# A change to a kernel

A Trainium2 kernel in raw Bass. Each change is traced through the code before it is run; then its result is given, and at the end why.

## The inputs

From the reference program:

~~~python
kernel_name = 'mk_gnn_resnorm_d2_gnn_r8_c1e341'
~~~

The reference program's inputs, by name, type and shape:

~~~text
x: float32 [6250, 256]
src: int32 [106250]
dst: int32 [106250]
edge_type_16: int32 [106250]
L0_gnn_relvectors: float32 [16, 256]
L0_gnn_w_ih: float32 [768, 256]
L0_gnn_w_hh: float32 [768, 256]
L0_gnn_b_ih: float32 [768]
L0_gnn_b_hh: float32 [768]
L1_gnn_W: float32 [256, 256]
~~~

## The kernel

This version passes the check below. Parts that the changes do not touch are left out, as marked.

~~~python
from contextlib import ExitStack
import concourse.bass as bass
from concourse import mybir
F32, BF16, F16, I32 = mybir.dt.float32, mybir.dt.bfloat16, mybir.dt.float16, mybir.dt.int32
ALU, ACT = mybir.AluOpType, mybir.ActivationFunctionType
AX_X = mybir.AxisListType.X
N, D, E, R = 6250, 256, 106250, 16
P = 128
NT = -(-N // P)
LAST = N - (NT - 1) * P
B = NT + 1
C = 832
# ... lines 13 to 16 left out
H = 8
NG = C // H
J = NG + NT - 1
S = 4
SC = 2 * H
KC = -(-C // P)
KROWS = [min(P, C - k * P) for k in range(KC)]
W0 = D + R
RS = W0 + R
FG = 7
U = 4
FIRST = 2 * U
BD = 30
BEFORE = 12
G3 = 3 * D
CH = 4
G = C // CH
H1 = 4
S1 = 4
NG1 = G // H1
J1 = NG1 + NT - 1
SUB = 16
RND = C // SUB
PB = 8
NB = G // PB
LOOPED = NB // U * U
THIRDS = NB // U
EARLY = (NT - 1) // U * U - 2 * U
ACT_TILES = 5 * FG
BANKS1 = (0, 1, 3, 4)
# ... lines 47 to 57 stand in the diff
    def value(self):
        return self.base + self.k
    def add(self, ins):
        ins.then_inc(self.sem, 1)
        self.k += 1
    def enter(self, i, per):
        self.first, self.per = self.value(), per
        self.base, self.k = i * per + self.first, 0
    def leave(self, trips):
        assert self.k == self.per, self.k
        self.base, self.k = self.first + trips * self.per, 0
def build(nc, x, src, dst, etype, rel, w_ih, w_hh, b_ih, b_hh, w1, out, table0, gdram, xpd):
    ctx = ExitStack()
    with ctx:
        def sb(name, shape, dt=F32):
            return ctx.enter_context(nc.sbuf_tensor(name, shape, dt))
        def sem(name):
            return ctx.enter_context(nc.semaphore(name))
        ps = ctx.enter_context(nc.psum_tensor("ps", [P, 8, 512], F32))
        iota = sb("iota", [P, IO])
        iota_p = sb("iota_p", [P, CH])
        ones_16 = sb("ones_16", [P, P], F16)
        ident = sb("ident", [P, P])
        ones = sb("ones", [P, P])
        neg_half = sb("neg_half", [P, NT])
        zero_bf = sb("zero_bf", [P, P], BF16)
        sums1 = sb("sums1", [P, B * D])
        taken = [0]
# ... lines 86 to 105 left out
        end_a = taken[0]
# ... lines 107 to 109 left out
        begin_b = taken[0]
# ... lines 111 to 113 left out
        end_b = taken[0]
        before = early(P)
        before_16 = early(P, dt=F16)
        xT = early(D)
        dump = early(SUB // 2, B)
# ... lines 119 to 124 stand in the diff
                size = 1
                for d in shape:
# ... lines 127 to 138 left out
        first = again(begin_b, end_b)
# ... lines 140 to 143 left out
        second = again(0, 3 * C)
# ... lines 145 to 151 left out
        g0, g1, cum, off, dif, sq = (planned(CH, B) for _ in range(6))
        past1 = planned(CH, J1)
        colrep1 = planned(CH, P)
        node_t1 = planned(CH * J1)
        grp1 = planned(CH * J1)
        grp_m1 = planned(CH * J1)
        permuted = again(0, end_a)
        def perm_buffers(part):
            return [(part(PB, P, dt=F16), part(PB, G, dt=F16), part(PB, P, dt=F16), part(PB, P, dt=F16))
# ... lines 161 to 166 stand in the diff
        b32 = sb("b32", [P, C])
        m16 = sb("m16", [P, C], F16)
        n16 = sb("n16", [P, C], F16)
        n_end = sb("n_end", [P, CH])
        m_end = sb("m_end", [P, CH])
        marks_n = sb("marks_n", [P, 2, G], F16)
        marks_m = sb("marks_m", [P, P], F16)
        col1 = sb("col1", [P, 3, CH])
        upto1 = sb("upto1", [P, CH])
# ... lines 176 to 178 left out
        deg_rs = sb("deg_rs", [P, NT])
# ... lines 180 to 188 left out
        steps_v = (steps_i[0:1, 0:(J + 2) * 5], steps_i[32:33, :])
        steps0 = steps_v[0].rearrange("p (j w) -> p j w", w=5)
        steps1 = steps_v[1].rearrange("p (j w) -> p j w", w=2)
        free_i, free1_i = steps_i[64:65, 0:P], steps_i[64:65, P:P + CH * NG1]
        node_p1 = sb("node_p1", [P, CH * J1 + 4])
        tkey = sb("tkey", [P, C])
# ... lines 195 to 197 left out
        sums0 = sb("sums0", [P, B * W0])
        wT = sb("wT", [P, 2, 2, G3])
        w1T = sb("w1T", [P, 2, D])
# ... lines 201 to 203 left out
        bias = sb("bias", [P, 4 * D])
        xt = sb("xt", [P, 2, D])
        at1 = [S1 * H1 * D]
        def late(*shape, dt=F32):
            size = 1
            for d in shape:
                size *= d
            words = size * (4 if dt in (F32, I32) else 2) // 4
            view = rows[:, at1[0]:at1[0] + words]
            at1[0] += words
            assert at1[0] <= (S * H + 1) * RS - R
            view = view if dt == F32 else view.bitcast(dt)
# ... lines 216 to 236 stand in the diff
            return [sem(f"{name}{n}") for n in range(2)]
        s_const, s_zero, s_pad, s_edges = sem("s_const"), sem("s_zero"), sem("s_pad"), sem("s_edges")
        s_w, s_brow = sem("s_w"), sem("s_brow")
        s_v = sem("s_v")
        s_sort = sem("s_sort")
        s_ones = sem("s_ones")
        s_wtr, s_wcp, s_bias_mm, s_bias = sem("s_wtr"), sem("s_wcp"), sem("s_bias_mm"), sem("s_bias")
        s_flag_in, s_flag_mm, s_flag, s_nat = sem("s_flag_in"), sem("s_flag_mm"), sem("s_flag"), sem("s_nat")
        s_cnt, s_cnt_mm, s_pos, s_stage = (sem(n) for n in ("s_cnt", "s_cnt_mm", "s_pos", "s_stage"))
        s_pay0, s_sign0, s_cnt_un, s_cnt_un_mm = sem("s_pay0"), sem("s_sign0"), sem("s_cnt_un"), sem("s_cnt_un_mm")
# ... lines 247 to 253 stand in the diff
        s_marks, s_marks_mm = sem("s_marks"), sem("s_marks_mm")
        s_grp, s_free = map(per_layer, ("s_grp", "s_free"))
        s_upto, s_upto_mm = sem("s_upto"), sem("s_upto_mm")
        s_chunk, s_past, s_plan_mm, s_plan_rd = sem("s_chunk"), sem("s_past"), sem("s_plan_mm"), sem("s_plan_rd")
        s_exp = sem("s_exp")
        s_rows = [sem(f"s_rows{k}") for k in range(S * H)]
# ... lines 260 to 272 stand in the diff
                    for c in range(2):
# ... lines 274 to 279 left out
        def _(sp):
# ... lines 281 to 303 left out
            def groups(n, table, count, ring, h, steps):
# ... lines 305 to 307 left out
                with sp.Fori(0, count // ring - 1) as i:
                    for s in range(ring):
                        done = sp.value_load(table[0:1, bass.ds(i * ring + s, 1)], min_val=1, max_val=steps)
                        sp.wait_ge(s_mm[n], done)
                        sp.sem_inc(s_free[n], 1)
                        arrived(n, i + (s + 2) // ring, (s + 2) % ring, h)
# ... lines 314 to 342 stand in the diff
                             sums1[0:rws, bass.ds(t * D, tiles * D)].rearrange("p (s d) -> p s d", d=D)
                             ).then_inc(s_ost, 16)
            with sp.Fori(0, ACT_TILES // FG) as i:
                sp.wait_ge(s_o, i * FG + FG)
                put(i * FG, FG, P)
            sp.wait_ge(s_od, FG)
            put(ACT_TILES, FG, P)
# ... lines 350 to 356 stand in the diff
            Q = nc.gpsimd
            Q.memset(src_i, PAD_KEY).then_inc(s_pad, 1)
            Q.memset(dst_i, PAD_KEY).then_inc(s_pad, 1)
            Q.memset(next_i, PAD_KEY).then_inc(s_pad, 1)
# ... lines 361 to 416 left out
            def gather(n, source, ring, h, stride, known):
# ... lines 418 to 427 left out
                with pool.Fori(0, C // width // 2) as i:
                    for p in range(2):
                        pool.wait_ge(s_ids[n], i * 2 + (p + 1))
                        for s in range(ring):
# ... lines 432 to 435 left out
                            for k in range(h):
                                at = (s * h + k) * stride
                                pool.indirect_dma_start(
                                    rows[:, at:at + D], None, source,
# ... lines 440 to 452 stand in the diff
                Q.tensor_tensor(rs_all[:, a:z], ve_all[:, a:z], neg_half[:, 0:z - a], ALU.pow).then_inc(s_root, 1)
                pool.wait_ge(s_root, q + 1)
                Q.tensor_tensor(mean_all[:, a:z], mean_all[:, a:z], rs_all[:, a:z], ALU.mult).then_inc(s_shift, 1)
        @block.vector
        def _(dve):
# ... lines 458 to 460 left out
            def note(ins):
                order[0].add(ins)
            def settle():
                dve.wait_ge(order[0].sem, order[0].value())
            def step(ins):
                note(ins)
                settle()
# ... lines 468 to 563 left out
            def one_hot(out_ap, keys, count, width):
                return V.tensor_tensor(
                    out_ap, ps[:, 6, 0:width].rearrange("p (a v) -> p a v", a=1).to_broadcast([P, count, width]),
                    keys.rearrange("p (k a) -> p k a", a=1).to_broadcast([P, count, width]), ALU.is_equal)
            def hots(j, h, tiles, load=None):
# ... lines 569 to 579 left out
                V.tensor_tensor(
                    rows[:, bass.ds(dest, H * RS)].rearrange("p (k w) -> p k w", w=RS)[:, :, 0:R],
                    ps[:, 6, 0:R].rearrange("p (a v) -> p a v", a=1).to_broadcast([P, H, R]),
# ... lines 583 to 593 stand in the diff
                        hots(j, j, tiles_of(j))
                before_loop = own.value()
                with dve.Fori(first // U, last // U) as i:
                    if noted:
                        own.base, own.k = (i - first // U) * noted + before_loop, 0
                    tiles = tiles_of(i * U + 2)
                    for u in range(U):
                        j, h = i * U + u, u % 2
                        if task:
                            task(i - first // U, u)
# ... lines 604 to 615 stand in the diff
                    assert own.k == noted
                    own.base, own.k = before_loop + (last - first) // U * noted, 0
            def walk_second(first, last, body, task=None, done=None):
# ... lines 619 to 676 left out
            def counting(r, h):
# ... lines 678 to 689 stand in the diff
                                   ps[:, 4:6, 0:SUB // 2 * B]))
# ... lines 691 to 723 left out
            def plan_second():
# ... lines 725 to 744 left out
                dve.sem_inc(s_past, 1)
                floor_of(n_end[0:NT, :], col1[0:NT, 2, :], P)
                step(V.scalar_tensor_tensor(m_end[0:NT, :], n_end[0:NT, :], -float(P), col1[0:NT, 2, :],
                                            ALU.mult, ALU.add))
# ... lines 749 to 759 stand in the diff
                step(V.reduce_sum(upto1[0:NG1, :], past1[0:NG1], axis=AX_X))
# ... lines 761 to 763 left out
                                            ALU.mult, ALU.add))
# ... lines 765 to 780 stand in the diff
                        q = u // every
                        slot = bufs[q % 2]
                        at = i * per + (g * NB + first + q)
                        dve.wait_ge(s_pp, at + 1)
                        one_hot(slot[0], m16[:, bass.ds(at * PB, PB)], PB, P).then_inc(s_pm, 1)
                        one_hot(slot[1], n16[:, bass.ds(at * PB, PB)], PB, G).then_inc(s_pm, 1)
                return task
# ... lines 788 to 794 left out
            def extract(g, scratch):
                part = slice(g * G, (g + 1) * G)
# ... lines 797 to 807 stand in the diff
                dve.sem_inc(s_tix, G // (S1 * H1) + (1 if g == CH - 1 else 0))
            def gates(t, k):
                dve.wait_ge(s_gi, t + 1)
                dve.wait_ge(s_gx[k], (t - k) * 16 + 32)
                V.tensor_tensor(gate[:, k, :], ps[:, 3, :], xpl[:, k, 0:2 * D], ALU.add).then_inc(s_sum_rz, 1)
                V.tensor_tensor(tA, ps[:, 4, 0:D], bias[:, 2 * D:3 * D], ALU.add).then_inc(s_sum_n, 1)
            def candidate(t, k):
                dve.wait_ge(s_rz, t + 1)
# ... lines 816 to 847 stand in the diff
                                            ALU.mult, ALU.add))
# ... lines 849 to 967 left out
            dve.wait_ge(s_xps[0], (NT - 1) * 8 + 32)
            dve.wait_ge(s_xps[1], (NT - 1) * 8 + 16)
# ... lines 970 to 997 stand in the diff
                    walk_second(at, at + NG1, U)
                    walk_second(at + NG1, at + NG1 + EARLY, 5 * U, done=0)
# ... lines 1000 to 1006 stand in the diff
                walk_second(at + U, at + 2 * U, U)
# ... lines 1008 to 1021 left out
        def _(act):
# ... lines 1023 to 1086 left out
            def values(at, slot):
                act.wait_ge(s_pm, at * 2 + 2)
                for dest, numbers in ((slot[2], a32), (slot[3], b32)):
# ... lines 1090 to 1105 stand in the diff
                    act.wait_ge(s_gi, t)
                A.copy(redT, ps[:, 2, 0:D]).then_inc(s_redT, 1)
            def open_gates(t, k):
                act.wait_ge(s_sum_rz, t + 2)
                A.activation(gate[:, k, :], gate[:, k, :], ACT.Tanh, scale=0.5).then_inc(s_rz, 1)
            def tanh_of(t):
                act.wait_ge(s_t2, t + 1)
                A.activation(nn, tA, ACT.Tanh).then_inc(s_n, 1)
            def node_over(t):
# ... lines 1115 to 1153 stand in the diff
                        values(i * 2 + (g * NB + p), perm1[p])
            act.wait_ge(s_shift, 1)
            with act.Fori(0, ACT_TILES // FG) as i:
                for s in range(FG):
                    part = sums1[:, bass.ds(i * (FG * D) + s * D, D)]
# ... lines 1159 to 1161 left out
        def _(pe):
# ... lines 1163 to 1212 left out
            def walk(first, last, beside=None):
                with pe.Fori(first // U, last // U) as i:
                    for u in range(U):
                        walk_step(0, W0, i * U + u, u)
                        if beside:
                            beside(i - first // U, u)
            def walk_second(first, last, body, beside=None):
                with pe.Fori(0, (last - first) // body) as i:
                    for u in range(body):
                        walk_step(1, D, i * body + (first + u), u)
                        if beside:
                            beside(i, u)
# ... lines 1225 to 1280 left out
            def batch(at, slot):
                pe.wait_ge(s_pv, at * (2 * PB) + 2 * PB)
                for k in range(PB):
                    for w in range(2):
                        last = M.matmul(ps[:, 7, w * G:(w + 1) * G], slot[2 + w][:, k, :], slot[1][:, k, :],
                                        start=False, stop=False)
                last.then_inc(s_pp, 1)
            def begin_chunk(g):
                if g:
                    pe.wait_ge(s_ext, g)
                clear(7, 2 * G)
# ... lines 1292 to 1309 stand in the diff
                last.then_inc(s_rt, 1)
            def inputs(t):
                pe.wait_ge(s_redT, t + 1)
                pe.wait_ge(s_sum_rz, t + 1)
                pe.wait_ge(s_sum_n, t + 1)
                for c in range(2):
                    M.matmul(ps[:, 3, :], redT[:, c * P:c * P + P], wT[:, 0, c, 0:2 * D], start=(c == 0), stop=(c == 1))
                for c in range(2):
# ... lines 1318 to 1345 stand in the diff
            plan()
# ... lines 1347 to 1366 left out
            at += RND - XP - U
# ... lines 1368 to 1409 stand in the diff
                    walk_second(at, at + J1, 5 * U)
# ... lines 1411 to 1444 left out
~~~

## The check

Each version is built for the chip and then run in the instruction-level simulator with its race detector on. The run must end, and the outputs must be finite and agree with the reference within bounds. A version can fail by a data race, a semaphore race, a deadlock, NaN or inf, wrong values, a read of memory that it has not written, or a refusal by the build. The simulator fills memory that was never written with NaN and refuses most reads of bytes that still belong to an earlier tile. The race detector takes semaphore waits and drains, with what follows from them, as order. Queue order serves between TensorE's matmuls and transposes, except in the row-tile case below; on another engine it does not order a compute instruction's write after an earlier compute instruction's read, whatever the distance. It also counts as data races, when nothing orders them, two engines on one PSUM bank and 32-partition quadrant, reads included; two matmuls from different row tiles of one tiling mode into one bank and quadrant; and two Pool instructions in which different Q7 cores both read or both write the same 16 partitions, the cores being counted from each operand's start partition. A wait on an engine's compute instruction covers its earlier compute instructions. Most reads of SBUF or PSUM bytes last written under another tensor's name are refused, padding included.

## Change 1, to the kernel above

~~~diff
--- before.py
+++ after.py
@@ -47,11 +47,19 @@
 XB = RND // U * 2
 XP = (NT - 1 - XB) // 2 * U
 IO = max(J, G)
+WIN = FIRST + 2 * RND
+OWN_A = 19
+OWN_B = 1 + -(-(NT - 1 - OWN_A) // FG)
+W8 = 2 * U
+LAST_ROOTS = ((40, 4), (44, 2), (46, 2), (48, 1))
+LAST_NODES = {40: (36,), 41: (37,), 42: (38,), 43: (39,), 44: (40,), 45: (41, 42), 46: (43, 44), 47: (45,), 48: (46,),
+              49: (47, 48)}
+GUESS = 0x5f3759df
 MAGIC = 1.5 * 2.0 ** 23
 EPS = 1e-5
-assert NG1 + NT - 1 == J1 and ACT_TILES <= EARLY and S == S1 == U and NB - THIRDS * U == 2 and (J1 - (3 * THIRDS + 2) * U) % (5 * U) == 0 and NT % 2 == 1 and NT % FG == 0 and NG % (2 * S) == 0 and C % (2 * SC) == 0 and J % U == 0 and J1 % U == 0
+assert NG1 + NT - 1 == J1 and ACT_TILES <= EARLY and S == S1 == U and NB - THIRDS * U == 2 and WIN + 2 * U + 4 * W8 == J and 2 + 4 * 6 == NB and WIN % U == 0 and (J1 - (3 * THIRDS + 2) * U) % (5 * U) == 0 and NT % 2 == 1 and NT % FG == 0 and NG % (2 * S) == 0 and C % (2 * SC) == 0 and J % U == 0 and J1 % U == 0
 assert C * P >= E and C % (S * H) == 0 and RND % U == 0 and SUB % CH == 0 and NG1 % S1 == 0 and G % PB == 0
-assert FIRST + 2 * RND + LOOPED <= J and B * SUB <= 1024
+assert NG + NT - 1 + 6 < WIN + NT and B * SUB <= 1024
 class Count:
     def __init__(self, sem):
         self.sem, self.base, self.k = sem, 0, 0
@@ -119,6 +127,7 @@
         ttyp = early(C, dt=BF16)
         past_by = early(B)
         signs0 = early(B - BD + 1)
+        assert end_b + 2 * W0 + D <= taken[0] - (B - BD + 1) - B - C // 2 and end_a + 2 * G3 + 3 * D + 64 <= begin_b
         def again(first, last):
             at = [first]
             def part(*shape, dt=F32):
@@ -161,6 +170,18 @@
                     for _ in range(2)]
         perm0 = perm_buffers(permuted)
         xp = again(end_a, end_a + 2 * C)(2, G3)
+        beside = again(end_a, end_b)
+        xpl = beside(2, G3)
+        tA, nn, dy = beside(D), beside(D), beside(D)
+        st, mv = beside(6), beside(U, 2)
+        var4, half4, sq4, root4 = (beside(U) for _ in range(4))
+        beside = again(begin_b, end_b)
+        gate = beside(2, 2 * D)
+        ycT, yc, g_out = beside(D), beside(U, D), beside(2, D)
+        beside = again(end_b, end_b + 2 * W0 + D)
+        red, redT = beside(2, W0), beside(D)
+        cnT = again(taken[0], B * D)(P)[0:R, :]
+        deg_half, deg_sq, deg_root = (again(begin_b + 64 * k, begin_b + 64 * k + NT)(NT) for k in range(3))
         stage_i = sb("stage_i", [P, 2, SC], I32)
         stage_v = sb("stage_v", [P, 2, SC, 2])
         a32 = sb("a32", [P, C])
@@ -216,21 +237,11 @@
             if len(shape) == 2:
                 view = view.rearrange("p (a b) -> p a b", a=shape[0])
             return view
-        gate = late(2, 2 * D)
-        red = late(2, W0)
-        yc = late(2, D)
-        xpl = late(2, G3)
-        tA, nn, redT, ycT, dy = late(D), late(D), late(D), late(D), late(D)
-        cnT = late(P)[0:R, :]
-        at1[0] = S1 * H1 * D
         perm1 = perm_buffers(late)
         scratch1 = late(2 * G)
         at1[0] = S1 * H1 * D
         st_all, mv_all = late(U, 6), late(U, 2)
         ve_all, mean_all, rs_all = late(NT), late(NT), late(NT)
-        st = sb("st", [P, 2, 6])
-        mv = sb("mv", [P, 2, 2])
-        ve = sb("ve", [P, NT])
         rs = sb("rs", [P, NT])
         rd = sb("rd", [P, NT])
         def per_layer(name):
@@ -247,7 +258,7 @@
         s_tidx, s_tix, s_sums0 = sem("s_tidx"), sem("s_tix"), sem("s_sums0")
         s_slot = [sem(f"s_slot_{k}") for k in range(SC)]
         s_table = sem("s_table")
-        s_deg_oh, s_deg_mm, s_deg1, s_degr = sem("s_deg_oh"), sem("s_deg_mm"), sem("s_deg1"), sem("s_degr")
+        s_deg_oh, s_deg_mm, s_own = sem("s_deg_oh"), sem("s_deg_mm"), per_layer("s_own")
         s_before, s_degc, s_tot, s_seen = sem("s_before"), sem("s_degc"), sem("s_tot"), sem("s_seen")
         s_o2, s_run, s_prod, s_part = sem("s_o2"), sem("s_run"), sem("s_prod"), sem("s_part")
         s_pm, s_pv, s_pp, s_ext = sem("s_pm"), sem("s_pv"), sem("s_pp"), sem("s_ext")
@@ -260,13 +271,21 @@
         s_ids, s_oh, s_mm, s_acc = map(per_layer, ("s_ids", "s_oh", "s_mm", "s_acc"))
         s_go = sem("s_go")
         s_vgo = sem("s_vgo")
-        s_x, s_xps, s_gx, s_gst, s_ost = per_layer("s_xin"), per_layer("s_xps"), per_layer("s_gx"), sem("s_gst"), sem("s_ost")
+        s_x, s_xps, s_gx, s_gst, s_ost = per_layer("s_xin"), per_layer("s_xps"), per_layer("s_gx"), per_layer("s_gst"), sem("s_ost")
         s_xtr, s_xT, s_xp, s_xpv = sem("s_xtr"), sem("s_xT"), sem("s_xp"), sem("s_xpv")
         s_var, s_root, s_shift, s_od = sem("s_var"), sem("s_root"), sem("s_shift"), sem("s_od")
         s_redc, s_cn, s_cnT, s_rt, s_redT = (sem(n) for n in ("s_redc", "s_cn", "s_cnT", "s_rt", "s_redT"))
         s_gi, s_sum_rz, s_sum_n, s_rz, s_t2, s_n = (sem(n) for n in ("s_gi", "s_sum_rz", "s_sum_n", "s_rz", "s_t2", "s_n"))
-        s_y, s_ve, s_rs, s_yc, s_ct, s_ycT = (sem(n) for n in ("s_y", "s_ve", "s_rs", "s_yc", "s_ct", "s_ycT"))
+        s_y, s_ve, s_yc, s_ct, s_ycT = (sem(n) for n in ("s_y", "s_ve", "s_yc", "s_ct", "s_ycT"))
         s_rd, s_h, s_gev, s_x1, s_o = (sem(n) for n in ("s_rd", "s_h", "s_gev", "s_x1", "s_o"))
+        def batch_at(i, u):
+            if u < 0 or u % U == U - 1:
+                return None
+            q = 2 + u // U * (U - 1) + u % U
+            return i * (2 * U - 2) + q, q % 2
+        def group_of(t):
+            return t // U if t < LAST_ROOTS[1][0] else next(
+                LAST_ROOTS[0][0] // U + k for k, (a, n) in enumerate(LAST_ROOTS) if a <= t < a + n)
         def weight_tiles():
             for a in range(2):
                 for k in range(G3 // P):
@@ -314,29 +333,22 @@
                 for s in range(2, ring):
                     arrived(n, count // ring - 1, s, h)
             groups(0, free_i, NG, S, H, J)
-            def load_node(t, k, rws):
-                sp.dma_start(xt[0:rws, k, :], x[bass.ds(t * P, rws), :]).then_inc(s_gx[k], 16)
-                sp.dma_start(xpl[0:rws, k, :], xpd[bass.ds(t * P, rws), :]).then_inc(s_gx[k], 16)
-            def store_g(t, rws):
-                sp.wait_ge(s_gev, t + 2)
-                sp.dma_start(gdram[bass.ds(t * P, rws), :], sums1[0:rws, bass.ds(t * D, D)]).then_inc(s_gst, 16)
+            def own_rows(t, tiles, rws):
+                sp.dma_start(sums1[0:rws, t * D:(t + tiles) * D].rearrange("p (s d) -> p s d", d=D),
+                             gdram[t * P:t * P + rws + (tiles - 1) * P, :].rearrange("(s p) d -> p s d", p=rws)
+                             ).then_inc(s_own[t >= OWN_A], 16)
+            sp.wait_ge(s_pp, NB + 2)
             for k in range(2):
-                sp.wait_ge(s_xps[k], (NT + 1 - k) // 2 * 16 + 16)
-            sp.wait_ge(s_xtr, NT)
-            sp.wait_ge(s_mm[0], J)
-            load_node(0, 0, P)
-            load_node(1, 1, P)
-            with sp.Fori(0, NT // 2 - 1) as i:
-                for k in range(2):
-                    sp.wait_ge(s_t2, i * 2 + (k + 1))
-                    sp.wait_ge(s_y, i * 2 + (k + 1))
-                    load_node(i * 2 + (k + 2), k, P)
-                    store_g(i * 2 + k, P)
-            sp.wait_ge(s_t2, NT - 2)
-            sp.wait_ge(s_y, NT - 2)
-            load_node(NT - 1, 0, LAST)
-            for t in range(NT - 3, NT):
-                store_g(t, P if t < NT - 1 else LAST)
+                sp.wait_ge(s_gst[k], (OWN_A + 1 - k) // 2 * 16)
+            own_rows(0, OWN_A // 2, P)
+            own_rows(OWN_A // 2, OWN_A - OWN_A // 2, P)
+            for k in range(2):
+                sp.wait_ge(s_gst[k], (NT + 1 - k) // 2 * 16)
+            sp.wait_ge(s_x1, NT)
+            sp.wait_ge(s_sums0, 2)
+            for t in range(OWN_A, NT - 1, FG):
+                own_rows(t, min(FG, NT - 1 - t), P)
+            own_rows(NT - 1, 1, LAST)
             groups(1, free1_i, CH * NG1, S1, H1, CH * J1)
             def put(t, tiles, rws):
                 sp.dma_start(out[bass.ds(t * P, rws + (tiles - 1) * P), :].rearrange("(s p) d -> p s d", p=rws),
@@ -350,7 +362,6 @@
             sp.wait_ge(s_od, NT - ACT_TILES)
             put(NT - FG, FG - 1, P)
             put(NT - 1, 1, LAST)
-            sp.wait_ge(s_gst, NT * 16)
             sp.wait_ge(s_ost, (NT // FG + 1) * 16)
         @block.gpsimd
         def _(pool):
@@ -440,13 +451,9 @@
                                     bass.IndirectOffsetOnAxis(ap=ids[:, p, s * h + k:s * h + k + 1], axis=0)
                                 ).then_inc(s_rows[s * h + k], 16)
             gather(0, x[:, :], S, H, RS, s_tidx)
-            pool.wait_ge(s_deg1, 1)
-            Q.tensor_tensor(deg_rs[:, :], deg_rs[:, :], neg_half[:, :], ALU.pow).then_inc(s_degr, 1)
-            with pool.Fori(0, NT) as t:
-                pool.wait_ge(s_ve, t + 1)
-                Q.tensor_tensor(rs[:, bass.ds(t, 1)], ve[:, bass.ds(t, 1)], neg_half[:, 0:1],
-                                ALU.pow).then_inc(s_rs, 1)
-            pool.wait_ge(s_gst, NT * 16)
+            pool.wait_ge(s_ids[0], C // (S * H) + 1)
+            for k in range(2):
+                pool.wait_ge(s_gst[k], (NT + 1 - k) // 2 * 16)
             gather(1, gdram[:, :], S1, H1, D, s_tix)
             for q, (a, z) in enumerate(((0, EARLY), (EARLY, NT))):
                 pool.wait_ge(s_var, q + 1)
@@ -583,11 +590,16 @@
                     ttyp[:, bass.ds(tiles, H)].rearrange("p (k a) -> p k a", a=1).to_broadcast([P, H, R]),
                     ALU.is_equal).then_inc(s_oh[0], 1)
                 return loaded
-            def walk(first, last, task=None, late=None, after=None, noted=0):
-                def sums_at(j):
-                    return dve.value_load(steps_v[0][0:1, bass.ds(j * 5, 1)], min_val=0, max_val=NT * W0)
-                def tiles_of(j):
-                    return dve.value_load(steps_v[0][0:1, bass.ds(j * 5 + 1, 1)], min_val=0, max_val=C - H)
+            def sums_at(j):
+                return dve.value_load(steps_v[0][0:1, bass.ds(j * 5, 1)], min_val=0, max_val=NT * W0)
+            def tiles_of(j):
+                return dve.value_load(steps_v[0][0:1, bass.ds(j * 5 + 1, 1)], min_val=0, max_val=C - H)
+            def evict(j, h, at):
+                dve.wait_ge(s_mm[0], j + 1)
+                dve.wait_ge(s_acc[0], j + 2)
+                dest = sums0[:, bass.ds(at, W0)]
+                V.tensor_tensor(dest, dest, ps[:, h, 0:W0], ALU.add).then_inc(s_acc[0], 1)
+            def walk(first, last, task=None, after=None, noted=0):
                 if first == 0:
                     dve.sem_inc(s_acc[0], 2)
                     for j in range(2):
@@ -604,12 +616,7 @@
                         at = hots(j + 2, (u + 2) % U, tiles, lambda: sums_at(j))
                         if u < U - 1:
                             tiles = tiles_of(j + 3)
-                        dve.wait_ge(s_mm[0], j + 1)
-                        dve.wait_ge(s_acc[0], j + 2)
-                        dest = sums0[:, bass.ds(at, W0)]
-                        V.tensor_tensor(dest, dest, ps[:, h, 0:W0], ALU.add).then_inc(s_acc[0], 1)
-                        if late:
-                            late(i - first // U, u)
+                        evict(j, h, at)
                     if after:
                         after(i - first // U)
                 if noted:
@@ -678,12 +685,21 @@
                 dve.wait_ge(s_deg_mm, r + 1)
                 round_hots(oh_lo[:, h], lo1, r, P).then_inc(s_deg_oh, 1)
                 round_hots(oh_hi[:, h], hi1, r, B).then_inc(s_deg_oh, 1)
+            def roots(dest, value, half, sq, root, sign):
+                step(V.tensor_scalar(sq.bitcast(I32), value.bitcast(I32), 1, None, ALU.logical_shift_right))
+                step(V.tensor_scalar(root.bitcast(I32), sq.bitcast(I32), -1.0, float(GUESS), ALU.mult, ALU.add))
+                for k in range(3):
+                    step(V.tensor_tensor(sq, root, root, ALU.mult))
+                    step(V.tensor_tensor(sq, sq, half, ALU.mult))
+                    step(V.scalar_tensor_tensor(dest if k == 2 else root, sq, 1.5, root, sign, ALU.mult))
             def first_places():
                 dve.wait_ge(s_deg_mm, RND + 3)
                 step(V.tensor_copy(degc, ps[:, 4:6, 0:SUB // 2 * B]))
                 dve.sem_inc(s_degc, 1)
                 step(V.reduce_sum(deg_rs[:, :], degc.rearrange("p a (s b) -> p b (a s)", b=B)[:, 0:NT, :], axis=AX_X))
-                V.tensor_scalar(deg_rs[:, :], deg_rs[:, :], 1.0, None, ALU.add).then_inc(s_deg1, 1)
+                step(V.tensor_scalar(deg_rs[:, :], deg_rs[:, :], 1.0, None, ALU.add))
+                step(V.tensor_scalar(deg_half, deg_rs[:, :], -0.5, None, ALU.mult))
+                roots(deg_rs[:, :], deg_rs[:, :], deg_half, deg_sq, deg_root, ALU.add)
                 step(V.memset(z1, 0.0))
                 dve.wait_ge(s_tot, 1)
                 step(V.tensor_copy(tot.rearrange("p g i b -> p (g i b)").rearrange("p (a w) -> p a w", a=2),
@@ -749,11 +765,11 @@
                 for g in range(CH):
                     note(V.tensor_scalar(n_end[0:NT, g:g + 1], n_end[0:NT, g:g + 1], float(g * G), None, ALU.subtract))
                 dve.wait_ge(s_plan_mm, 2)
-                note(V.tensor_copy(node_t1, ps[:, 2, 0:CH * J1]))
-                note(V.tensor_scalar(node_p1[:, 0:CH * J1], ps[:, 2, 0:CH * J1], float(P), None, ALU.mult))
+                note(V.tensor_copy(node_t1, ps[:, 5, 0:CH * J1]))
+                note(V.tensor_scalar(node_p1[:, 0:CH * J1], ps[:, 5, 0:CH * J1], float(P), None, ALU.mult))
                 for g in range(CH):
                     part = slice(g * J1, (g + 1) * J1)
-                    step(V.scalar_tensor_tensor(grp1[:, part], ps[:, 3, part], float(g * NG1), iota[:, 0:J1],
+                    step(V.scalar_tensor_tensor(grp1[:, part], ps[:, 7, part], float(g * NG1), iota[:, 0:J1],
                                                 ALU.add, ALU.add))
                     step(V.tensor_scalar(grp1[:, part], grp1[:, part], float(g * NG1 + NG1 - 1), None, ALU.min))
                     step(V.tensor_scalar(past1[0:NG1, g, :], grp1[0:NG1, part], iota_p[0:NG1, g:g + 1], None, ALU.is_le))
@@ -765,16 +781,14 @@
                 dve.wait_ge(s_upto_mm, 2)
                 for g in range(CH):
                     part = slice(g * NG1, (g + 1) * NG1)
-                    note(V.tensor_scalar(free1_i[:, part], ps[64:65, 2, part], float(g * J1), None, ALU.add))
+                    note(V.tensor_scalar(free1_i[:, part], ps[64:65, 5, part], float(g * J1), None, ALU.add))
                 settle()
                 dve.sem_inc(s_plan_rd, 1)
-            def permute(g, q, bufs):
-                slot = bufs[q % 2]
-                at = g * NB + q
-                dve.wait_ge(s_pp, at + 1)
-                columns = bass.ds(at * PB, PB)
-                one_hot(slot[0], m16[:, columns], PB, P).then_inc(s_pm, 1)
-                one_hot(slot[1], n16[:, columns], PB, G).then_inc(s_pm, 1)
+            def offset_hots(q, slot):
+                dve.wait_ge(s_pp, q + 1)
+                one_hot(perm0[slot][0], m16[:, bass.ds(q * PB, PB)], PB, P).then_inc(s_pm, 1)
+            def bucket_hots(q, slot):
+                one_hot(perm0[slot][1], n16[:, bass.ds(q * PB, PB)], PB, G).then_inc(s_pm, 1)
             def permute_in(g, first, bufs, every, per):
                 def task(i, u):
                     if u % every == 0:
@@ -797,11 +811,12 @@
                 hb, lo = scratch[:, 0:G], scratch[:, G:2 * G]
                 dve.wait_ge(s_pp, (g + 1) * NB + 2)
                 dve.wait_ge(s_marks_mm, g + 1)
+                bank = 2 if g else 0
                 step(V.tensor_scalar(hb, ps[:, 7, G:2 * G], -(P - 1) / 2, 1.0 / P, ALU.add, ALU.mult))
                 step(V.tensor_scalar(hb, hb, MAGIC, None, ALU.add))
                 step(V.tensor_scalar(hb, hb, MAGIC, None, ALU.subtract))
                 step(V.scalar_tensor_tensor(lo, hb, -float(P), ps[:, 7, G:2 * G], ALU.mult, ALU.add))
-                note(V.scalar_tensor_tensor(tkey[:, part], ps[:, 2, 0:G], float(P), lo, ALU.mult, ALU.add))
+                note(V.scalar_tensor_tensor(tkey[:, part], ps[:, bank, 0:G], float(P), lo, ALU.mult, ALU.add))
                 step(V.scalar_tensor_tensor(hb, ps[:, 7, 0:G], 8.0, hb, ALU.mult, ALU.add))
                 step(V.tensor_copy(tidx[:, part], hb))
                 dve.sem_inc(s_ext, 1)
@@ -816,32 +831,41 @@
                 step(V.scalar_tensor_tensor(nn, gate[:, k, 0:D], 1.0, xpl[:, k, 2 * D:G3], ALU.add, ALU.mult))
                 dve.wait_ge(s_sum_n, t + 2)
                 V.tensor_tensor(tA, tA, nn, ALU.add).then_inc(s_t2, 1)
-            def blend(t, k):
+            def blend(t, k, m):
                 dve.wait_ge(s_n, t + 1)
+                if not isinstance(t, int) or t:
+                    dve.wait_ge(s_yc, t)
                 step(V.tensor_tensor(dy, xt[:, k, :], nn, ALU.subtract))
                 step(V.scalar_tensor_tensor(dy, gate[:, k, D:2 * D], 1.0, dy, ALU.subtract, ALU.mult))
                 V.scalar_tensor_tensor(dy, dy, 0.25, xt[:, k, :], ALU.mult, ALU.add).then_inc(s_y, 1)
                 dve.wait_ge(s_y, t + 1)
-                step(V.bn_stats(st[:, k, :], dy))
+                step(V.bn_stats(st, dy))
                 dve.sem_inc(s_vgo, 1)
-                step(V.bn_aggr(mv[:, k, :], st[:, k, :]))
-                V.tensor_scalar(ve[:, bass.ds(t, 1)], mv[:, k, 1:2], EPS / 4, None, ALU.add).then_inc(s_ve, 1)
-                V.tensor_scalar(yc[:, k, :], dy, mv[:, k, 0:1], None, ALU.subtract).then_inc(s_yc, 1)
-            def scale_node(t, k):
-                dve.wait_ge(s_rs, t + 1)
-                V.tensor_tensor(rd[:, bass.ds(t, 1)], rs[:, bass.ds(t, 1)], deg_rs[:, bass.ds(t, 1)],
-                                ALU.mult).then_inc(s_rd, 1)
-                dve.wait_ge(s_yc, t + 1)
-                V.tensor_scalar(sums0[:, bass.ds(t * W0, D)], yc[:, k, :], rs[:, bass.ds(t, 1)], None,
-                                ALU.mult).then_inc(s_x1, 1)
-            def node(t, k, more=True):
-                blend(t, k)
-                if more:
-                    gates(t + 1, 1 - k)
-                scale_node(t, k)
-                if more:
-                    candidate(t + 1, 1 - k)
-            NODE_STEPS = 5
+                V.bn_aggr(mv[:, m, :], st).then_inc(s_ve, 1)
+            def node_roots(t, m, tiles):
+                dve.wait_ge(s_ve, t + tiles)
+                part = slice(0, tiles)
+                note(V.tensor_scalar(var4[:, part], mv[:, m:m + tiles, 1], EPS / 4, None, ALU.add))
+                step(V.tensor_scalar(half4[:, part], mv[:, m:m + tiles, 1], EPS / 4, 0.5, ALU.add, ALU.mult))
+                dest = rs[:, bass.ds(t, tiles)]
+                roots(dest, var4[:, part], half4[:, part], sq4[:, part], root4[:, part], ALU.subtract)
+                V.tensor_tensor(rd[:, bass.ds(t, tiles)], dest, deg_rs[:, bass.ds(t, tiles)], ALU.mult).then_inc(s_rd, 1)
+            def node_beside(t, u, tiles, now=None, more=True):
+                j = t + WIN
+                at = hots(j + 2, (u + 2) % U, tiles, lambda: sums_at(j))
+                tiles = tiles_of(j + 3) if more else None
+                candidate(t, u % 2)
+                if now is not None:
+                    offset_hots(*now)
+                blend(t, u % 2, u % U)
+                gates(t + 1, (u + 1) % 2)
+                if now is not None:
+                    bucket_hots(*now)
+                if u % U == U - 1:
+                    node_roots(t - (U - 1), 0, U)
+                evict(j, u % 2, at)
+                return tiles
+            NODE_NOTES = 4 * W8 + 2 * 13
             def whole(t):
                 part = sums1[:, bass.ds(t * D, D)]
                 note(V.scalar_tensor_tensor(part, part, deg_rs[:, bass.ds(t, 1)], sums0[:, bass.ds(t * W0, D)],
@@ -970,28 +994,36 @@
             split_places()
             plan_second()
             dve.sem_inc(s_pp, 2)
-            walk(at, at + LOOPED, late=permute_in(0, 0, perm0, 1, U))
-            at += LOOPED
-            for q in range(LOOPED, NB):
-                permute(0, q, perm0)
             mark(0)
-            walk(at, J)
-            dve.wait_ge(s_acc[0], J + 2)
-            extract(0, ttyp.bitcast(F32))
             gates(0, 0)
-            candidate(0, 0)
-            dve.wait_ge(s_degr, 1)
-            with dve.Fori(0, NT // 2) as i:
-                own.enter(i, 2 * NODE_STEPS)
-                for k in range(2):
-                    node(i * 2 + k, k)
-            own.leave(NT // 2)
-            node(NT - 1, 0, False)
+            tiles = tiles_of(WIN + 2)
+            for u in range(U):
+                tiles = node_beside(u, u, tiles, (u, u) if u < 2 else None, u < U - 1)
+            with dve.Fori(0, 4) as i:
+                own.enter(i, NODE_NOTES)
+                tiles = tiles_of(i * W8 + (WIN + U + 2))
+                for u in range(W8):
+                    tiles = node_beside(i * W8 + (U + u), u, tiles, batch_at(i, u), u < W8 - 1)
+            own.leave(4)
+            tiles = tiles_of(WIN + U + 4 * W8 + 2)
+            for u in range(U):
+                tiles = node_beside(U + 4 * W8 + u, u, tiles, None, u < U - 1)
+            for t in range(J - WIN, NT):
+                candidate(t, t % 2)
+                blend(t, t % 2, t % U)
+                if t == J - WIN:
+                    dve.wait_ge(s_acc[0], J + 2)
+                    extract(0, ttyp.bitcast(F32))
+                for first, tiles in LAST_ROOTS:
+                    if first + tiles - 1 == t:
+                        node_roots(first, first % U, tiles)
+                if t < NT - 1:
+                    gates(t + 1, (t + 1) % 2)
             settle()
-            note(V.memset(sums1[:, NT * D:B * D], 0.0))
-            settle()
-            dve.wait_ge(s_gev, NT + 1)
+            step(V.memset(sums1[:, (NT - 1) * D:B * D], 0.0))
+            dve.sem_inc(s_sums0, 1)
             dve.wait_ge(s_x1, NT)
+            dve.wait_ge(s_own[0], 2 * 16)
             for g in range(CH):
                 at = g * J1
                 if g == CH - 1:
@@ -1000,7 +1032,12 @@
                     publish()
                     walk_second(at + NG1 + EARLY, at + J1, 2 * U, done=EARLY)
                     break
-                walk_second(at, at + THIRDS * 3 * U, 3 * U, permute_in(g + 1, 0, perm1, 3, U))
+                if g == 0:
+                    walk_second(at, at + 3 * U, 3 * U, permute_in(1, 0, perm1, 3, U))
+                    dve.wait_ge(s_own[1], OWN_B * 16)
+                    walk_second(at + 3 * U, at + THIRDS * 3 * U, 3 * U, permute_in(1, U, perm1, 3, U))
+                else:
+                    walk_second(at, at + THIRDS * 3 * U, 3 * U, permute_in(g + 1, 0, perm1, 3, U))
                 at += THIRDS * 3 * U
                 walk_second(at, at + U, U, permute_in(g + 1, THIRDS * U, perm1, 2, 2))
                 mark(g + 1)
@@ -1090,16 +1127,20 @@
                     for k in range(PB):
                         A.activation(dest[:, k, :], slot[0][:, k, :], ACT.Identity,
                                      scale=numbers[:, bass.ds(at * PB + k, 1)]).then_inc(s_pv, 1)
-            with act.Fori(0, NB // 2) as i:
-                for p in range(2):
-                    values(i * 2 + p, perm0[p])
+            def scaled(at, slot, w):
+                bufs = perm0[slot]
+                act.wait_ge(s_pm, at * 2 + 1)
+                for k in range(PB):
+                    A.activation(bufs[2 + w][:, k, :], bufs[0][:, k, :], ACT.Identity,
+                                 scale=(a32, b32)[w][:, bass.ds(at * PB + k, 1)]).then_inc(s_pv, 1)
             def bring(t, k):
                 if not isinstance(t, int) or t > 1:
                     act.wait_ge(s_rt, t - 1)
+                    act.wait_ge(s_acc[0], t + (NG + 2))
                 A.copy(red[:, k, :], sums0[:, bass.ds(t * W0, W0)]).then_inc(s_redc, 1)
             def counts_over(t):
                 act.wait_ge(s_cn, t + 1)
-                A.copy(cnT, ps[0:R, 0, 0:P]).then_inc(s_cnT, 1)
+                A.copy(cnT, ps[0:R, 2, D:D + P]).then_inc(s_cnT, 1)
             def sums_over(t):
                 act.wait_ge(s_rt, t + 1)
                 if not isinstance(t, int) or t:
@@ -1115,39 +1156,86 @@
                 act.wait_ge(s_ct, t + 1)
                 act.wait_ge(s_h, t + 1)
                 A.copy(ycT, ps[:, 5, 0:D]).then_inc(s_ycT, 1)
-            def put_g(t):
+            def load_node(t, k, rws):
+                act.dma_start(xt[0:rws, k, :], x[bass.ds(t * P, rws), :]).then_inc(s_gx[k], 16)
+                act.dma_start(xpl[0:rws, k, :], xpd[bass.ds(t * P, rws), :]).then_inc(s_gx[k], 16)
+            def centre(t, m):
+                act.wait_ge(s_ve, t + 1)
+                if not isinstance(t, int) or t >= U:
+                    act.wait_ge(s_ct, t - (U - 1))
+                    act.wait_ge(s_x1, t - (U - 1))
+                A.activation(yc[:, m, :], dy, ACT.Identity, bias=mv[:, m, 0:1], scale=-1.0).then_inc(s_yc, 1)
+            def put_g(t, m, group, rws):
+                k = m % 2
                 act.wait_ge(s_h, t + 2)
-                act.wait_ge(s_rd, t + 1)
-                A.activation(sums1[:, bass.ds(t * D, D)], ps[:, 7, 0:D], ACT.Identity,
+                act.wait_ge(s_rd, group + 1)
+                if not isinstance(t, int) or t >= 2:
+                    act.wait_ge(s_gst[k], (t - k) * 8)
+                A.activation(g_out[:, k, :], ps[:, 5, D:2 * D], ACT.Identity,
                              scale=rd[:, bass.ds(t, 1)]).then_inc(s_gev, 1)
-            def node(t, k, left):
-                if left > 2:
-                    counts_over(t + 2)
-                node_over(t)
-                if left > 1:
-                    open_gates(t + 1, 1 - k)
-                if left > 2:
-                    sums_over(t + 2)
-                put_g(t)
-                if left > 1:
-                    tanh_of(t + 1)
-                if left > 3:
-                    bring(t + 3, 1 - k)
-            act.wait_ge(s_acc[0], J + 2)
+                A.activation(sums0[:, bass.ds(t * W0, D)], yc[:, m, :], ACT.Identity,
+                             scale=rs[:, bass.ds(t, 1)]).then_inc(s_x1, 1)
+                act.wait_ge(s_gev, t + 2)
+                act.dma_start(gdram[bass.ds(t * P, rws), :], g_out[0:rws, k, :]).then_inc(s_gst[k], 16)
+            def node_beside(t, u, group, now=None, done=True):
+                if done:
+                    node_over(t - U)
+                counts_over(t + 2)
+                tanh_of(t)
+                centre(t, u % U)
+                load_node(t + 2, u % 2, P)
+                open_gates(t + 1, (u + 1) % 2)
+                if now is not None:
+                    scaled(*now, 0)
+                if done:
+                    put_g(t - U, u % U, group, P)
+                bring(t + 3, (u + 1) % 2)
+                sums_over(t + 2)
+                if now is not None:
+                    scaled(*now, 1)
+            act.wait_ge(s_acc[0], WIN + 2)
+            act.wait_ge(s_xp, NT)
             bring(0, 0)
             bring(1, 1)
             counts_over(0)
             sums_over(0)
             counts_over(1)
+            sums_over(1)
+            bring(2, 0)
+            for k in range(2):
+                act.wait_ge(s_xps[k], (NT + 1 - k) // 2 * 16 + 16)
+            act.wait_ge(s_xtr, NT)
+            act.wait_ge(s_past, 2)
+            load_node(0, 0, P)
+            load_node(1, 1, P)
             open_gates(0, 0)
-            bring(2, 0)
-            sums_over(1)
-            tanh_of(0)
-            with act.Fori(0, NT // 2 - 1) as i:
-                for k in range(2):
-                    node(i * 2 + k, k, 4)
-            for t in range(NT - 3, NT):
-                node(t, t % 2, NT - t)
+            for u in range(U):
+                node_beside(u, u, 0, (u, u) if u < 2 else None, False)
+            with act.Fori(0, 4) as i:
+                for u in range(W8):
+                    node_beside(i * W8 + (U + u), u, i * 2 + u // U, batch_at(i, u))
+            for u in range(U):
+                node_beside(U + 4 * W8 + u, u, W8)
+            for t in range(J - WIN, NT):
+                for d in LAST_NODES[t]:
+                    node_over(d)
+                    if d == LAST_NODES[t][0]:
+                        tanh_of(t)
+                    put_g(d, d % U, group_of(d), P)
+                if t < NT - 2:
+                    counts_over(t + 2)
+                centre(t, t % U)
+                if t < NT - 2:
+                    load_node(t + 2, t % 2, P if t < NT - 3 else LAST)
+                if t < NT - 3:
+                    bring(t + 3, (t + 1) % 2)
+                if t < NT - 2:
+                    sums_over(t + 2)
+                if t < NT - 1:
+                    open_gates(t + 1, (t + 1) % 2)
+            for d in LAST_NODES[NT]:
+                node_over(d)
+                put_g(d, d % U, group_of(d), P if d < NT - 1 else LAST)
             for g in range(1, CH):
                 with act.Fori(0, NB // 2) as i:
                     for p in range(2):
@@ -1292,18 +1380,17 @@
             def marks(g):
                 clear(7, 2 * G, False)
                 pe.wait_ge(s_marks, g + 1)
-                M.matmul(ps[:, 2, 0:G], ones_16[0:NT, :], marks_n[0:NT, 0, :], start=True, stop=False)
-                M.matmul(ps[:, 2, 0:G], marks_m[0:NT, :], marks_n[0:NT, 1, :], start=False, stop=True
+                bank = 2 if g else 0
+                M.matmul(ps[:, bank, 0:G], ones_16[0:NT, :], marks_n[0:NT, 0, :], start=True, stop=False)
+                M.matmul(ps[:, bank, 0:G], marks_m[0:NT, :], marks_n[0:NT, 1, :], start=False, stop=True
                          ).then_inc(s_marks_mm, 1)
             def counts_over(t, k):
                 pe.wait_ge(s_redc, t + 1)
                 if not isinstance(t, int) or t:
-                    pe.wait_ge(s_cnT, t)
-                M.transpose(ps[0:R, 0, 0:P], red[:, k, D:W0], ident[:, :]).then_inc(s_cn, 1)
+                    pe.wait_ge(s_redT, t)
+                M.transpose(ps[0:R, 2, D:D + P], red[:, k, D:W0], ident[:, :]).then_inc(s_cn, 1)
             def sums_over(t, k):
                 pe.wait_ge(s_cnT, t + 1)
-                if not isinstance(t, int) or t:
-                    pe.wait_ge(s_redT, t)
                 for c in range(2):
                     M.matmul(ps[:, 2, c * P:c * P + P], red[:, k, c * P:c * P + P], ident[:, :], start=True, stop=False)
                     last = M.matmul(ps[:, 2, c * P:c * P + P], rel_s[:, c * P:c * P + P], cnT, start=False, stop=True)
@@ -1318,28 +1405,32 @@
                     last = M.matmul(ps[:, 4, 0:D], redT[:, c * P:c * P + P], wT[:, 0, c, 2 * D:G3],
                                     start=(c == 0), stop=(c == 1))
                 last.then_inc(s_gi, 1)
-            def node_over(t, k):
+            def node_over(t, m):
                 pe.wait_ge(s_yc, t + 1)
                 pe.wait_ge(s_ycT, t + 1)
+                pe.wait_ge(s_gev, t + 1)
                 for c in range(2):
-                    last = M.transpose(ps[:, 5, c * P:c * P + P], yc[:, k, c * P:c * P + P], ident[:, :])
+                    last = M.transpose(ps[:, 5, c * P:c * P + P], yc[:, m, c * P:c * P + P], ident[:, :])
                 last.then_inc(s_ct, 1)
             def second(t):
                 pe.wait_ge(s_ycT, t + 2)
-                pe.wait_ge(s_gev, t + 1)
                 for c in range(2):
-                    last = M.matmul(ps[:, 7, 0:D], ycT[:, c * P:c * P + P], w1T[:, c, :],
+                    last = M.matmul(ps[:, 5, D:2 * D], ycT[:, c * P:c * P + P], w1T[:, c, :],
                                     start=(c == 0), stop=(c == 1))
                 last.then_inc(s_h, 1)
-            def node(t, k, left):
-                if left > 1:
-                    inputs(t + 1)
-                if left > 2:
-                    counts_over(t + 2, k)
-                node_over(t, k)
-                if left > 2:
-                    sums_over(t + 2, k)
-                second(t)
+            def node_beside(t, u, now=None, done=True):
+                if done:
+                    node_over(t - U, u % U)
+                counts_over(t + 2, u % 2)
+                inputs(t + 1)
+                walk_step(0, W0, t + WIN, u)
+                if done:
+                    second(t - U)
+                sums_over(t + 2, u % 2)
+                if now is not None:
+                    q, slot = now
+                    pe.wait_ge(s_pm, q * 2 + 2)
+                    batch(q, perm0[slot])
             count(s_cnt_un, s_cnt_un_mm)
             expand()
             count(s_cnt, s_cnt_mm)
@@ -1368,42 +1459,48 @@
             walk(at, at + U, placing_last)
             at += U
             hidden(NT - 1)
+            pe.wait_ge(s_xpv, 2 * NT + 2)
+            counts_over(0, 0)
+            sums_over(0, 0)
+            counts_over(1, 1)
+            inputs(0)
+            sums_over(1, 1)
             pe.wait_ge(s_past, 2)
-            M.matmul(ps[:, 2, 0:CH * J1], ones[0:NT, :], past1[0:NT].rearrange("p g j -> p (g j)"),
+            M.matmul(ps[:, 5, 0:CH * J1], ones[0:NT, :], past1[0:NT].rearrange("p g j -> p (g j)"),
                      start=True, stop=True)
             for g in range(CH):
-                last = M.matmul(ps[:, 3, g * J1:(g + 1) * J1], colrep1[0:NT, g, :], past1[0:NT, g, :],
+                last = M.matmul(ps[:, 7, g * J1:(g + 1) * J1], colrep1[0:NT, g, :], past1[0:NT, g, :],
                                 start=True, stop=True)
             last.then_inc(s_plan_mm, 1)
             pe.wait_ge(s_upto, 2)
             for g in range(CH):
-                last = M.matmul(ps[64:65, 2, g * NG1:(g + 1) * NG1], upto1[0:NG1, g:g + 1], ident[0:NG1, 0:NG1],
+                last = M.matmul(ps[64:65, 5, g * NG1:(g + 1) * NG1], upto1[0:NG1, g:g + 1], ident[0:NG1, 0:NG1],
                                 start=True, stop=True)
             last.then_inc(s_upto_mm, 1)
             pe.wait_ge(s_plan_rd, 2)
             begin_chunk(0)
             for u in range(U):
-                walk_step(0, W0, at + u, u)
-                if u:
-                    batch(u - 1, perm0[(u - 1) % 2])
-            walk(at + U, at + LOOPED, lambda i, u: batch(i * U + (U + u - 1), perm0[(u + 1) % 2]))
-            at += LOOPED
-            for q in range(LOOPED - 1, NB):
-                batch(q, perm0[q % 2])
+                node_beside(u, u, (u - 1, u - 1) if 0 < u < 3 else None, False)
+            with pe.Fori(0, 4) as i:
+                for u in range(W8):
+                    node_beside(i * W8 + (U + u), u, batch_at(i, u - 1))
+            for u in range(U):
+                node_beside(U + 4 * W8 + u, u)
+            pe.wait_ge(s_acc[0], J + 2)
             marks(0)
-            walk(at, J)
-            pe.wait_ge(s_ext, 1)
-            counts_over(0, 0)
-            sums_over(0, 0)
-            counts_over(1, 1)
-            sums_over(1, 1)
-            inputs(0)
-            with pe.Fori(0, NT // 2 - 1) as i:
-                for k in range(2):
-                    node(i * 2 + k, k, 4)
-            for t in range(NT - 3, NT):
-                node(t, t % 2, NT - t)
-            pe.wait_ge(s_gev, NT + 1)
+            for t in range(J - WIN, NT):
+                for d in LAST_NODES[t]:
+                    node_over(d, d % U)
+                    second(d)
+                if t < NT - 2:
+                    counts_over(t + 2, t % 2)
+                if t < NT - 1:
+                    inputs(t + 1)
+                if t < NT - 2:
+                    sums_over(t + 2, t % 2)
+            for d in LAST_NODES[NT]:
+                node_over(d, d % U)
+                second(d)
             for g in range(CH):
                 at = g * J1
                 if g == CH - 1:
~~~

### Trace

1. Hunks in order.
 - Constants: WIN, OWN_A, OWN_B, W8, LAST_ROOTS, LAST_NODES, GUESS and the asserts.
 - Views of the early arena: xpl, tA, nn, dy, st, mv, var4..root4; gate, ycT, yc (4 slots), g_out (2 slots); red, redT; cnT; deg_half, deg_sq, deg_root. The old `late` views, st, mv and ve go.
 - Semaphores: s_own replaces s_deg1 and s_degr; s_gst becomes a pair; s_rs goes. `batch_at` and `group_of` are added.
 - SP: node loads and g stores go; `own_rows` reads gdram into sums1.
 - Pool: the pow work goes; waits on s_ids[0] and s_gst[k].
 - DVE: `evict` is split out, `roots` added; second plan moves to banks 5 and 7; marks(0) to bank 0; `node_beside` merges node, walk and permute steps.
 - ACT: `scaled`, `load_node`, `centre`, `put_g`, `node_beside`, and a tail.
 - PE: counts move to bank 2 columns 256..383, `second` to bank 5 columns 256..511; `node_beside` and a tail.

2. Numbers. NT=49, LAST=106, NG=104, J=152, NG1=52, J1=100, RND=52, NB=26, WIN=8+104=112, OWN_A=19, OWN_B=1+ceil(29/7)=6. WIN+8+32=152=J; 2+24=26=NB; 104+48+6=158 < 161; (100-80)%20=0. The new asserts hold. Nodes 0..39 run beside the walk (4 + 32 + 4) and 40..48 in the tail.

3. Space in the arena. xpl+tA+nn+dy+small is 1536+768+30=2334 words, within the asserted 2368. red+redT is 544+256=800, against before+before_16+xT+dump = 128+64+256+400 = 848, so that assert holds. The values of end_a, begin_b and end_b stand in left-out lines, so other overlaps (deg_half at begin_b, own_rows over words 0..4863) cannot be settled here.

4. `roots` arithmetic. Is the sign right? In `node_roots` half is positive and each pass makes (sq*half-1.5)*root, which flips the sign; three passes give a negative rs. `centre` writes yc = mean - dy, also negated, so rs*yc and rd*(W1 yc) come out positive. The degree case uses half=-0.5*v and +1.5, with no flip. Converting the shifted bits through fp32 costs only low bits of the guess, which three Newton passes repair. Closed.

5. Batches. `batch_at(i,u)` gives q=2,3,4 for u=0..2 and 5,6,7 for u=4..6, plus 6i, so 2..25 after 0 and 1. Slots are q%2 and 6i is even. `offset_hots` waits `s_pp` q+1, with 2 given up front, so batch q-2 is done. PE does batch q one step later, and s_pv grows 16 per batch, meeting `at * (2 * PB) + 2 * PB`. Closed.

6. Bank 2. PE `counts_over(t)` waits `s_redT` t, so ACT has read the sums of t-1; `sums_over` waits `s_cnT` t+1. Bank 5: `second` waits `s_ycT` t+2, `node_over` waits `s_gev` t+1, and ACT's copy waits `s_ct` t+1 and `s_h` t+1. With one initial count on s_gev, s_h and s_ycT, as the +2 waits need, ACT and PE alternate on the bank. Closed.

7. g stores. `put_g` waits `s_gst[k]` at (t-k)*8: t=2 gives 16, t=3 gives 16, t=18 gives 144. One store per slot is in flight. SP waits (20//2)*16=160 and (19//2)*16=144, which cover tiles 0..18. s_own[0] gets 2 increments of 16, and s_own[1] gets starts 19,26,33,40,47 plus the last tile, 6 in all. Closed.

8. Loads. ACT issues `load_node(t + 2, ...)` after `centre(t)`, which waited `s_ve` t+1, so DVE's reads of xt[k] and xpl[k] for t are over. `gates` waits (t-k)*16+32, two DMAs per load. Closed.

9. yc slots. yc has U=4 slots. Node t is written by `centre(t, u % U)`, and node t-4 is read from the same slot by `put_g(t - U, u % U, ...)`. `centre` carries the guards
 `act.wait_ge(s_ct, t - (U - 1))` and `act.wait_ge(s_x1, t - (U - 1))`.
 Who increments s_x1? The printed increment is in `put_g`: `A.activation(sums0[...], yc[:, m, :], ...).then_inc(s_x1, 1)`. The removed `scale_node` was the old one.

10. First trips on ACT. For t=0..3 `node_beside` is called with done False: no put_g, and since t is an int below U, no s_x1 wait. After these, s_x1 has had no increment.
 Next is `with act.Fori(0, 4) as i`, i=0, u=0, t=4. The order on the ACT queue is `node_over(t - U)`, `counts_over(t + 2)`, `tanh_of(t)`, `centre(t, u % U)`, `load_node`, `open_gates`, `scaled`, and only then `put_g(t - U, u % U, group, P)`.
 `centre(4)` has a register t, so the guard applies: wait s_x1 >= 4-3 = 1. The increment that makes 1 is in `put_g(0)`, later on the same ACT stream. ACT cannot pass the wait to reach it.

11. Could s_x1 hold an initial count? The end waits say otherwise: `dve.wait_ge(s_x1, NT)` and SP's `sp.wait_ge(s_x1, NT)` ask for exactly one count per node, where the old code's semaphore with an initial count, s_gev, was awaited at `NT + 1`. The removed `scale_node` gave NT increments for the same DVE wait. Even with a spare count, `centre(4)` would overwrite yc slot 0 before `put_g(0)` reads it, so the sequence is wrong in itself.

12. Middle trip: t=20 would wait s_x1 >= 17, which is put_g(0..16), with put_g(16) still behind it. The same cycle exists on every trip. The tail is ordered otherwise: at t=40, `node_over(36)` and `put_g(36)` precede `centre(40)`, so s_x1 >= 37 can be met there.

13. Can another engine release ACT? DVE at t=4 finishes `blend(4)` but needs `s_yc` >= 5 in `blend(5)`, and `candidate(5)` needs `s_rz` from `open_gates(5)`, which is behind the wait. PE in t=4 does counts_over(6), inputs(5), its walk step, second(0) and sums_over(6), then at t=5 `node_over(1)` waits `s_gev` 2, from put_g(0). Pool and SP wait on s_gst. All stop.

14. Weighing. The cycle of step 10 is on one queue and holds on every schedule. An unseen overlap in the arena might be met earlier but nothing printed shows one. The forecast is that ACT hangs at t=4 on s_x1, ending as a deadlock.

Verdict before the run: it deadlocks (chance of passing: 3 in 100).

### Result

The version deadlocked.

~~~text
DeadlockException: Deadlock detected!
simulate(): machine quiescent with 11 timeline(s) still parked — deadlock:
  Core 0: ACT waits for an instruction of its own.
  The program has branches, so an instruction said to be still to come may never run.
  Core 0: ACT is stuck at I-13442 (Activation, kernel.py:1167): s_x1 (Sem252) is 0 and must be >= 1. ACT I-13548 (Activation, kernel.py:1176) would add 1, but comes 29 instructions after this wait, on the same engine; 24 more instructions would add to it.
  Core 0: PL is stuck at I-928 (EventSemaphore, just before kernel.py:449): s_free0 (Sem165) is 84 and must be >= 85. SP I-121 (EventSemaphore, just after kernel.py:329) adds 1 on each pass of its loop, and SP is stuck in that loop at I-121; 3 more instructions would add to it.
  Core 0: DVE is stuck at I-4071 (TensorScalarPtr, kernel.py:831): s_rz (Sem241) is 5 and must be >= 6. ACT I-13458 (Activation, kernel.py:1151) would add 1, but comes 5 instructions after I-13442, where ACT is stuck; 19 more instructions would add to it.
  Core 0: SP is stuck at I-121 (EventSemaphore, just after kernel.py:329): s_mm0 (Sem210) is 117
~~~

## Trying a fix

Steps 9 to 12 already found this. ACT is stuck in `centre(4)` with `s_x1` at 0 and 1 needed; the increment at line 1176 is in `put_g(0)`, 29 instructions later on ACT. DVE's `s_rz`, 5 against 6, follows. The repair must run `put_g(t - U)` before `centre(t)`, as the tail does.

~~~diff
--- before.py
+++ after.py
@@ -1183,4 +1183,6 @@
                 counts_over(t + 2)
                 tanh_of(t)
+                if done:
+                    put_g(t - U, u % U, group, P)
                 centre(t, u % U)
                 load_node(t + 2, u % 2, P)
@@ -1188,6 +1190,4 @@
                 if now is not None:
                     scaled(*now, 0)
-                if done:
-                    put_g(t - U, u % U, group, P)
                 bring(t + 3, (u + 1) % 2)
                 sums_over(t + 2)
~~~

`put_g(t - 4)` now raises `s_x1` to t-3 before `centre(t)` asks for it, and reads its `yc` slot first. It needs `second(t - 4)` on PE, which needs only `gates(t)`, the sums of t+1 and one-hots built two steps earlier, so no new cycle appears. `s_rd` was raised in DVE's preceding step or earlier. Counts stay the same. The remaining risk is a fault behind t=4 that the deadlock hid, such as an overlap in the arena whose bounds stand in left-out lines. Chance of passing: 77 in 100.

The patched version passed the check.

The run confirms that with `put_g(t - U)` ahead of `centre(t)` the check passes; the patched version was not run on a chip. The patch cures the cycle and keeps the guard. It gives up the overlap of `centre`, the loads and `open_gates` with `second(t - U)`. The try's "must run `put_g(t - U)` before `centre(t)`" is stricter than the cycle asks: only the `s_x1` activation, behind its `s_rd` wait, has to come first. Moving it alone is untested. The try's list of what `second(t - 4)` needs is also incomplete: `second` waits for `s_ycT`, and PE's earlier instructions of that step wait for `s_yc`, `s_gev` and `s_redc`. ACT makes all of these before the moved `put_g(t - 4)`, so no cycle follows from them.

## Why change 1 failed

The rule comes from the code and the message: an in-order engine cannot pass a wait whose count can be reached only by an increment that its own later instruction makes. The Trainium skill's PSUM page says the ScalarE queue is strict FIFO, so a chip would hang too (not run). Before the change, DVE wrote `yc` in `blend` and read it in `scale_node` of the same node, so no refill stood between a node's write and that read.

The trace in hindsight. The forecast was right. Step 10 decided it, and the patched version, which reverses the order it names, passes.

Step 1 is too broad where it says of Pool that "the pow work goes": the degree and per-node roots go, but the last `ALU.pow`, into `rs_all`, stays.

Step 13 is false where it says "Pool and SP wait on s_gst": the message has Pool waiting for `s_free0` and SP in its `groups` loop, so neither had reached its `s_gst` waits.

Step 11's doubt about an initial count is settled: `s_x1` is 0. Step 6's initial counts on `s_gev`, `s_h` and `s_ycT` rest on left-out lines. Step 3 leaves arena overlaps open for the same reason; the patched version's pass showed no fault from them.

To carry over. For each wait on an in-order engine, find which instructions make the increments that it needs. If the count cannot be reached without one from the same engine, that one must be issued before the wait, on every trip on which the wait applies. A change that moves both the refill of a ring slot and its last read onto one engine, as here, calls for this check.
